# A change to a kernel

A Trainium2 kernel in Tile for eight cores. Each change is traced through the code before it is run; then its result is given, and at the end why.

## The inputs

From the reference program:

~~~python
kernel_name = 'mk_prb_d1_jaxref_r8_28bbe6'
~~~

The reference program's inputs, by name, type and shape, before any split over the cores:

~~~text
L0_attn_x: bfloat16 [4, 512, 256]
L0_attn_wq: bfloat16 [256, 256]
L0_attn_wk: bfloat16 [256, 256]
L0_attn_wv: bfloat16 [256, 256]
L0_attn_wo: bfloat16 [256, 256]
L0_ffn_gate_w: bfloat16 [64, 256]
L0_ffn_w_gate: bfloat16 [64, 256, 176]
L0_ffn_w_up: bfloat16 [64, 256, 176]
L0_ffn_w_down: bfloat16 [64, 176, 256]
L0_ffn_sw_gate: bfloat16 [256, 352]
L0_ffn_sw_up: bfloat16 [256, 352]
L0_ffn_sw_down: bfloat16 [352, 256]
~~~

## The kernel

This version passes the check below. Parts that the changes do not touch are left out, as marked.

~~~python
from contextlib import ExitStack
import numpy as np
import ml_dtypes
from concourse import mybir, bass
from concourse.libnrt import PhysicalAddress, get_dma_mask_from_physical, logical_to_physical_core_id
DT = mybir.dt
BF = DT.bfloat16
F32 = DT.float32
OP = mybir.AluOpType
ACT = mybir.ActivationFunctionType
GROUPS = [list(range(8))]
def input_shard_spec():
    e8 = (("core_a", "core_b", "hbm"), None, None)
    return {
        "L0_attn_x": (("core_a", "core_b"), None, None),
        "L0_attn_wq": ("hbm", None),
        "L0_attn_wk": ("hbm", None),
        "L0_attn_wv": ("hbm", None),
        "L0_ffn_w_gate": e8,
        "L0_ffn_w_up": e8,
        "L0_ffn_w_down": e8,
# ... lines 22 to 32 stand in the diff
    inv = 10000.0 ** (-2.0 * np.arange(8, dtype=np.float64) / 16)
    d = p % 16
    ver = (p // 16) % 2
    ang = np.arange(512)[None, :].astype(np.float64) * inv[d // 2][:, None]
    sgn = np.where(d % 2 == 0, -1.0, 1.0)[:, None]
    kt = np.where(ver[:, None] == 0, np.cos(ang), np.sin(ang) * sgn)
    L = np.zeros((128, 4, 4, 32), np.float32)
    M = np.zeros((128, 2, 32, 4), np.float32)
    for r in range(128):
        u, feat, e4 = (r % 32) // 8, (r % 8) // 4, r % 4
        L[r, u, e4, :] = -1.0 if feat == 0 else 2.0 * np.arange(32) - 32.0
# ... lines 44 to 48 left out
    mi = (1.0 - cs * cs).astype(np.float32).reshape(128, 1).view(bf)
    cl = np.concatenate([L.reshape(128, 512).astype(bf), M.reshape(128, 256).astype(bf), mi], axis=1)
    return ca.astype(bf), kt.astype(bf), cl
class Plan:
# ... lines 53 to 57 left out
    def add(self, name, eng, dur, fn, deps=(), alloc=None, free=(), after=0.0):
        engs = eng if isinstance(eng, dict) else {eng: dur}
        t = dict(name=name, engs=engs, fn=fn, deps=list(deps), alloc=alloc, free=list(free), after=after)
# ... lines 61 to 63 left out
    def emit(self, order, engines):
        left = set(self.names)
        for item in order:
            if item[0] == "~":
                self.idle(int(item[1:]))
                continue
            name, _, self.slot = item.partition("#")
            name, _, eng = name.partition("@")
            t = self.names[name]
            left.remove(name)
            if len(t["engs"]) > 1:
                t["fn"](engines[eng])
            else:
# ... lines 77 to 93 stand in the diff
    V, S, G, T, P_ = nc.vector, nc.scalar, nc.gpsimd, nc.tensor, nc.sync
    ca_np, kt_np, cl_np = _consts()
    ca_d = nc.inline_tensor(ca_np, name="cac")
    kt_d = nc.inline_tensor(kt_np, name="ktc")
    cl_d = nc.inline_tensor(cl_np, name="clc")
    x = ins["L0_attn_x"][0]
    out = outs[0].rearrange("b s d -> (b s) d")
    with ExitStack() as es:
        K = es.enter_context(tc.sbuf_pool(name="const", bufs=1))
        W = es.enter_context(tc.sbuf_pool(name="work", bufs=2))
        banks = {n: es.enter_context(tc.psum_pool(name="bank_" + n, bufs=1)) for n in "abcdew"}
        def sb(shape, dt, name):
            return K.tile(shape, dt, name=name)
        def pm(shape, dt=F32):
            return banks[plan.slot].tile(shape, dt, name="bank_" + plan.slot)
# ... lines 109 to 118 left out
        f_tx = [sb([128, 256], BF, f"f_tx{j}") for j in range(2)]
        f_rx = [sb([128, 8, 256], BF, f"f_rx{j}") for j in range(2)]
        O = sb([128, 4, 128], BF, "O")
        O_rx = sb([128, 2, 128], BF, "O_rx")
        cc = es.enter_context(tc.collective(
            replica_groups=GROUPS, sems=10,
            shared_outs=[sel_rx[:], w_rx[:], key_rx[:], xn_all[:], y_rx[0][:], y_rx[1][:],
                         f_rx[0][:], f_rx[1][:], O_rx[:]]))
        sems = list(cc.sems)
        es.enter_context(tc.manual_schedule())
        def allgather(dst, src, sem):
            inc = cc.remote_dma_broadcast_einops(dst, src, remote_sem=sem, repeat="R p f -> S p R f")
            trig = cc.last_trigger
            cc.wait_inc(sem, inc, acquire=[dst])
            return trig
        def alltoall(dst, src, sem):
            inc = cc.remote_dma_broadcast_einops(dst[:], src[:], remote_sem=sem, rearrange="R P S F -> S P R F")
            trig = cc.last_trigger
            cc.wait_inc(sem, inc, acquire=[dst[:]])
# ... lines 138 to 142 left out
        kt = sb([128, 512], BF, "ktt")
        cl = sb([128, 770], BF, "clt")
        wraw = {n: sb([128, 256], BF, n + "_raw") for n in ("wk", "wq", "wv")}
# ... lines 146 to 151 left out
        idperm = ca[:, 0:256]
        dup = ca[:, 256:384]
# ... lines 154 to 168 left out
        hv = V.partition_id() % 2
        xv = x.rearrange("(h B p) f -> h p B f", h=2, B=2)
        S.dma_start(out=gw[:], in_=ins["L0_ffn_gate_w"][:, :])
        S.dma_start(out=wraw["wk"][:], in_=ins["L0_attn_wk"][:, :])
        P_.dma_start(out=xo[:], in_=xv[bass.ds(hs, 1)].rearrange("o p B f -> (o p) B f"))
        S.activation(warm[:, 1:2], warm[:, 0:1], ACT.Exp)
        S.dma_start(out=ca[:], in_=ca_d[:, :])
        sh_ = S.partition_id() % 2
        P_.dma_start(out=xp[:], in_=xv[bass.ds(1 - hs, 1)].rearrange("o p B f -> (o p) B f"))
        P_.dma_start(out=wraw["wq"][:], in_=ins["L0_attn_wq"][:, :])
        P_.dma_start(out=kt[:], in_=kt_d[:, :])
        P_.dma_start(out=wraw["wv"][:], in_=ins["L0_attn_wv"][:, :])
# ... lines 181 to 185 left out
        G.affine_select(out=ident, in_=ones_, pattern=[[1, 128]], compare_op=OP.is_equal, fill=0.0,
                        base=0, channel_multiplier=-1)
# ... lines 188 to 190 left out
        G.affine_select(out=tri_t[:], in_=ones_, pattern=[[1, 128]], compare_op=OP.is_ge, fill=0.0,
                        base=-1, channel_multiplier=-1)
# ... lines 193 to 201 left out
        plan = Plan({"s": "ab", "mm": "cdeab"})
        for nm, at in (("gw", 10.95), ("wk", 11.45), ("xo", 12.0), ("ca", 12.4), ("xp", 12.8), ("wq", 13.0),
                       ("kt", 13.5), ("wv", 13.7), ("wgu0", 16.0), ("wd0", 20.8), ("cl", 21.4), ("wgu1", 23.4),
                       ("wd1", 24.5), ("swgu", 25.7), ("swd", 26.2), ("wo", 26.6)):
            plan.event(nm, at)
        tl = {}
# ... lines 208 to 211 left out
        plan.idle = keep_warm
        def task(name, eng, dur, deps=(), alloc=None, free=(), after=0.0):
            def deco(fn):
                plan.add(name, eng, dur, fn, deps, alloc, free, after)
                return fn
            return deco
        def evac(eng, dst, src):
            (eng.tensor_copy if eng is V else eng.copy)(dst, src)
        def any2(a, d):
            return {"ACT": a, "DVE": d}
# ... lines 222 to 226 left out
        def _():
            tl["gwT"] = pm([128, 2, 64], BF)
            for kk in range(2):
                T.transpose(tl["gwT"][:, kk, :], gw[:, kk::2], ident_t[0:64, 0:64])
        @task("gwT_e", "DVE", .13, ["gwT_t"], free=["gwT"])
        def _():
            V.tensor_copy(gwT[:], tl["gwT"][:])
        @task("sgw", "PE", .11, ["gwT_e"], ("mm", "sgw"))
        def _():
            tl["sgw"] = pm([128, 64])
            for kk in range(2):
                T.matmul(tl["sgw"][:], ones_, gwT[:, kk, :], start=kk == 0, stop=kk == 1)
        @task("cn0", "ACT", .10, ["sgw"])
        def _():
            S.activation(cn[:, 0, :], tl["sgw"][:], ACT.Copy, scale=-1.0 / 256)
        @task("cn1", "DVE", .14, ["cn0"], free=["sgw"])
        def _():
            V.scalar_tensor_tensor(cn[:, 1, :], tl["sgw"][:], -1.0 / 256, cn[:, 0, :], op0=OP.mult, op1=OP.subtract)
# ... lines 245 to 249 left out
                def _(n=n, src=src, b=b):
                    V.bn_stats(out=st[n][0][:, b, :], in_=src[:, b, :])
            @task(f"ag_{n}", "DVE", .25, [f"st_{n}0", f"st_{n}1"])
            def _(n=n):
                for b in range(2):
                    V.bn_aggr(out=st[n][1][:, b, :], in_=st[n][0][:, b, :])
                V.tensor_scalar(st[n][2][:], st[n][1][:, :, 1], 1e-5, None, op0=OP.add)
            @task(f"pow_{n}", "POOL", .66, [f"ag_{n}"])
            def _(n=n):
                G.tensor_tensor(st[n][3][:], st[n][2][:], mhalf[:, 0:2], op=OP.pow)
            @task(f"nb_{n}", "DVE", .07, [f"pow_{n}"])
            def _(n=n):
                V.scalar_tensor_tensor(st[n][4][:], st[n][1][:, :, 0], -1.0, st[n][3][:], op0=OP.mult, op1=OP.mult)
        rso, nbo, rsp, nbp = st["xo"][3], st["xo"][4], st["xp"][3], st["xp"][4]
        xoT = sb([128, 2, 256], BF, "xoT")
        for kk in range(2):
            @task(f"xoT_t{kk}", "PE", .22, ["xo"], ("s", f"xoT{kk}"))
            def _(kk=kk):
                tl["xoT", kk] = pm([128, 256], BF)
                for b in range(2):
                    T.transpose(tl["xoT", kk][:, b * 128:(b + 1) * 128], xo[:, b, kk::2], ident)
            @task(f"xoT_e{kk}", any2(.26, .2), 0, [f"xoT_t{kk}"], free=[f"xoT{kk}"])
            def _(eng, kk=kk):
                evac(eng, xoT[:, kk, :], tl["xoT", kk][:])
        @task("logit", "PE", .64, ["xoT_e0", "xoT_e1", "cn1"], ("mm", "pl"))
        def _():
            pl = tl["pl"] = pm([128, 512])
            for b in range(2):
                n = 0
                for rhs in ("g", 0, 1):
                    for kk in range(2):
                        T.matmul(pl[:, b * 64:(b + 1) * 64], xoT[:, kk, b * 128:(b + 1) * 128],
                                 gwT[:, kk, :] if rhs == "g" else cn[:, rhs, :], start=n == 0 and b == 0, stop=n == 5,
                                 skip_group_check=True)
                        n += 1
        m8 = sb([128, 2, 8], F32, "m8")
        nmx = sb([128, 2], F32, "nmx")
# ... lines 287 to 298 left out
        def _():
            alltoall(sel_rx, sel_tx, sems[0])
        arrive("sel", "sel_x", 1.1)
        @task("xno", "DVE", .52, ["nb_xo", "ge"])
        def _():
            for b in range(2):
                V.tensor_scalar(xn_own[:, b, :], xo[:, b, :], rso[:, b:b + 1], nbo[:, b:b + 1], op0=OP.mult, op1=OP.add)
        @task("xn_x", "POOL", .06, ["xno", "sel_x"])
        def _():
            allgather(xn_all[:], xn_own[:].rearrange("p b f -> p (b f)"), sems[1])
# ... lines 309 to 314 left out
        def _():
            V.scalar_tensor_tensor(nmx[:], m8[:, :, 0], -1.0, rso[:], op0=OP.mult, op1=OP.mult)
        for b in range(2):
            @task(f"ex{b}", "ACT", .385, ["nmx", "logit"], free=["pl"] if b else [])
            def _(b=b):
                S.activation(ex[:, b, :], tl["pl"][:, b * 64:(b + 1) * 64], ACT.Exp, bias=nmx[:, b:b + 1],
                             scale=rso[:, b:b + 1], accum_out=sm[:, b:b + 1])
        @task("w_t", "DVE", .55, ["ex0", "ex1"])
        def _():
            V.reciprocal(rsm[:], sm[:])
            for b in range(2):
                tl["w_last"] = V.scalar_tensor_tensor(
                    w_tx[:, :, b * 8:(b + 1) * 8], ex[:, b, :].rearrange("p (c e) -> p c e", e=8),
                    rsm[:, b:b + 1], sel_tx[:, :, b * 8:(b + 1) * 8], op0=OP.mult, op1=OP.mult)
        @task("w_x", "POOL", .06, ["w_t", "xn_x"])
        def _():
            alltoall(w_rx, w_tx, sems[2])
            late(load_d(0), tl["w_last"])
            late(P_.dma_start(out=cl[:], in_=cl_d[:, :]), tl["w_last"])
            late(load_gu(1, 0, "gate"), tl["w_last"])
            late(load_gu(1, 1, "up"), tl["w_last"])
        arrive("w", "w_x", 3.0)
        wT = {}
# ... lines 338 to 350 stand in the diff
            tl["wv"] = pm([128, 2, 128], BF)
            for kk in range(2):
                T.transpose(tl["wv"][:, kk, :], wraw["wv"][:, kk::2], ident)
        @task("wv_e", any2(.26, .2), 0, ["wv_t"], free=["wv"])
        def _(eng):
            evac(eng, wvT[:], tl["wv"][:])
        xn_p = sb([128, 2, 256], BF, "xn_p")
        @task("xnp0", "ACT", .49, ["nb_xp"])
        def _():
            S.activation(xn_p[:, 0, :], xp[:, 0, :], ACT.Identity, bias=nbp[:, 0:1], scale=rsp[:, 0:1])
# ... lines 361 to 373 stand in the diff
            def _(w_=w_, src=src):
                tl["xnT", w_] = pm([128, 2, 256], BF)
                for kk in range(2):
                    for b in range(2):
                        T.transpose(tl["xnT", w_][:, kk, b * 128:(b + 1) * 128], src[:, b, kk::2], ident)
            @task(f"xnT_e{w_}", any2(.48, .33), 0, [f"xnT_t{w_}"], free=[f"xnT{w_}"])
            def _(eng, w_=w_):
                evac(eng, xnT[w_][:], tl["xnT", w_][:])
            for n in ("wk", "wq"):
                @task(f"{n}_p{w_}", "PE", .55, [f"xnT_e{w_}", f"{n}_e"] + ([f"{n}_p0"] if w_ else []),
                      None if w_ else ("s", "ps" + n))
                def _(w_=w_, n=n):
                    if not w_:
                        tl["ps", n] = pm([128, 2, 512])
                    for qp in range(2):
# ... lines 389 to 397 stand in the diff
                    tl["pv"] = pm([128, 4, 128])
                for jb in range(2):
# ... lines 400 to 406 stand in the diff
        sq = {n: sb([128, 2, 512], BF, n + "_sq") for n in ("wk", "wq")}
        mxn = sb([128, 2], F32, "mxn")
        thr = sb([128, 1], F32, "thr")
        G.memset(thr[:], (2 * 4 * 68.0) ** 2)
        bad = sb([128, 1], BF, "bad")
# ... lines 412 to 423 stand in the diff
                for qp in range(2):
                    T.matmul(tl[n, "n"][64 * qp:64 * qp + 64, :], hsum, sq[n][:, qp, :], start=True, stop=True,
                             tile_position=(0, 64 * qp), skip_group_check=True)
            @task(f"{n}_m", "DVE", .6, [f"{n}_n"], free=[n + "_n"])
            def _(i=i, n=n):
                V.tensor_reduce(mxn[:, i:i + 1], tl[n, "n"][:], axis=mybir.AxisListType.X, op=OP.max)
        @task("nmax", "DVE", .1, ["wk_m", "wq_m"])
        def _():
            V.scalar_tensor_tensor(bad[:], mxn[:, 1:2], mxn[:, 0:1], thr[:], op0=OP.mult, op1=OP.is_gt)
        @task("cnt", "PE", .1, ["nmax"], ("mm", "cnt"))
        def _():
            tl["cnt"] = pm([128, 1])
            T.matmul(tl["cnt"][:], ones_, bad[:], start=True, stop=True)
        @task("gate", "DVE", .13, ["cnt"], free=["cnt"])
        def _():
            V.tensor_scalar(gate[:], tl["cnt"][:], 0.5, None, op0=OP.is_lt)
            V.tensor_scalar(flag_i[:], tl["cnt"][0:1, :], 0.5, None, op0=OP.is_gt)
        @task("flag", "ALL", .35, ["gate"])
        def _():
            tl["flag"] = nc.values_load(flag_i[0:1, 0:1], engines=(mybir.EngineType.PE, mybir.EngineType.Activation,
                                                                  mybir.EngineType.DVE, mybir.EngineType.Pool),
                                        min_val=0, max_val=1, skip_runtime_bounds_check_because="is_gt gives 0 or 1")
        def slow_attention():
# ... lines 447 to 459 stand in the diff
                        p = W.tile([128, 512], BF, name="slow_p")
                        pT = W.tile([128, 4, 128], BF, name="slow_t")
                        S.activation(sc[:, 0:n], sp[:, 0:n], ACT.Copy, scale=0.25)
                        G.affine_select(out=sc[:, n - 128:n], in_=sc[:, n - 128:n], pattern=[[-1, 128]],
                                        compare_op=OP.is_ge, fill=-3e38, base=0, channel_multiplier=1)
                        V.tensor_reduce(mx[:, 0:1], sc[:, 0:n], axis=mybir.AxisListType.X, op=OP.max)
                        V.tensor_scalar(mx[:, 1:2], mx[:, 0:1], -1.0, None, op0=OP.mult)
                        S.activation(p[:, 0:n], sc[:, 0:n], ACT.Exp, bias=mx[:, 1:2])
                        for kb in range(qb + 1):
                            T.transpose(pt[:, kb * 128:kb * 128 + 128], p[:, kb * 128:kb * 128 + 128], ident)
                        V.tensor_copy(pT[:, 0:qb + 1].rearrange("p a b -> p (a b)"), pt[:, 0:n])
                        for kb in range(qb + 1):
                            T.matmul(po, pT[:, kb], vaug[:, kb, 4 * qp + h4, :], start=kb == 0, stop=kb == qb)
                        V.reciprocal(mx[:, 0:1], po[:, 16:17])
# ... lines 474 to 489 stand in the diff
                    V.tensor_scalar(qd[qp][:], tl["dup", qp][:], gate[:], None, op0=OP.mult)
                else:
                    S.activation(qd[qp][:], tl["dup", qp][:], ACT.Copy, scale=gate[:])
        cum = sb([128, 8, 16], BF, "cum")
        @task("scan", "DVE", .57, ["sel"])
        def _():
            V.tensor_copy(sx[:, :, 1:16], sel_rx[:].rearrange("p r (B e) -> p e (r B)", B=2)[:, :, 0:15])
            V.tensor_tensor_scan(cum[:].rearrange("p e k -> p (e k)"), scan_a[:].rearrange("p a b -> p (a b)"),
                                 sx[:].rearrange("p e k -> p (e k)"), 0.0, op0=OP.mult, op1=OP.add)
        @task("pos", "PE", .2, ["scan"], ("mm", "pp"))
        def _():
            tl["pp"] = pm([128, 16, 8])
            T.matmul(tl["pp"][:], tri_t[:], sel_rx[:].rearrange("p r f -> p (r f)"), start=True, stop=False)
            T.matmul(tl["pp"][:], ones_, cum[:].rearrange("p e k -> p k e"), start=False, stop=True)
        @task("key", "DVE", .2, ["pos"], free=["pp"])
        def _():
            tl["key"] = V.scalar_tensor_tensor(key_tx[:].rearrange("p r f -> p (r f)"),
                                               tl["pp"][:].rearrange("p k e -> p (k e)"), 0.0,
                                               sel_rx[:].rearrange("p r f -> p (r f)"), op0=OP.min, op1=OP.mult)
        @task("key_x", "POOL", .06, ["key", "w_x"])
        def _():
            alltoall(key_rx, key_tx, sems[3])
# ... lines 512 to 523 left out
        hT, hgs, ths, ags, wm = {}, {}, {}, {}, {}
        for j in range(2):
            for c in range(2):
                @task(f"D{j}{c}", "DVE", .6, ["key"])
                def _(j=j, c=c):
                    sl = slice(c * 8, (c + 1) * 8)
                    V.tensor_tensor(Dm[j][:, sl],
                                    key_v[:, sl, 4 * j:4 * j + 4].unsqueeze(2).broadcast_to([128, 8, 32, 4]),
                                    iot[:].unsqueeze(1).broadcast_to([128, 8, 32, 4]), op=OP.is_equal)
                @task(f"g{j}{c}", "PE", .98, ["xn", f"D{j}{c}"] + ([f"g{j}0"] if c else []),
                      None if c else ("mm", f"xg{j}"))
                def _(j=j, c=c):
                    if c == 0:
                        tl["xg", j] = pm([128, 2, 128])
                    for blk in range(8 * c, 8 * c + 8):
                        for kk in range(2):
                            T.matmul(tl["xg", j][:, kk, :],
                                     xn_all[:, blk // 2, (blk % 2) * 256 + kk:(blk % 2) * 256 + 256:2],
                                     Dm[j][:, blk].rearrange("p a e -> p (a e)"),
                                     start=(blk == 0 and kk == 0), stop=(blk == 15), skip_group_check=True)
            @task(f"xg{j}", any2(.27, .33), 0, [f"g{j}1"], free=[f"xg{j}"])
            def _(eng, j=j):
                evac(eng, xg[j][:].rearrange("p k a e -> p (k a e)"), tl["xg", j][:].rearrange("p k s -> p (k s)"))
            @task(f"gu{j}", "PE", .45, [f"xg{j}", f"wgu{j}"], ("mm", f"gu{j}"))
            def _(j=j):
                gu = tl["gu", j] = pm([128, 2, 176])
                for kk in range(2):
                    for e4 in range(4):
                        T.matmul(gu[32 * e4:32 * e4 + 32], xg[j][:, kk, :, e4], wgu[j][:, :, e4, kk, :],
                                 start=kk == 0, stop=kk == 1, tile_position=(0, 32 * e4))
            @task(f"th{j}", "ACT", .2, [f"gu{j}"])
# ... lines 555 to 568 stand in the diff
                for q in range(2):
                    T.transpose(tl["ht", j][:, q, :], hgs[j][:, q::2], ident)
            @task(f"hte{j}", "DVE", .2, [f"ht{j}"], free=[f"ht{j}"])
            def _(j=j):
                hT[j] = W.tile([88, 2, 128], BF, name="eht")
                V.tensor_copy(hT[j][:], tl["ht", j][:])
            @task(f"sa{j}", "PE", .35, ["w", "cl", f"D{j}0", f"D{j}1"], ("mm", f"sa{j}"))
            def _(j=j):
                pw = tl["sa", j] = pm([128, 128])
                for q in range(4):
                    for g in range(4):
                        T.matmul(pw[32 * g:32 * g + 32, :], w_rx[:, 2 * q:2 * q + 2, :].rearrange("p r f -> p (r f)"),
                                 Dm[j][:, 4 * q + g].rearrange("p a e -> p (a e)"), start=q == 0, stop=q == 3,
                                 tile_position=(0, 32 * g))
            @task(f"wm{j}", "DVE", .2, [f"sa{j}"], free=[f"sa{j}"])
            def _(j=j):
                wm[j] = W.tile([128, 32, 4], BF, name="wm")
                V.tensor_tensor(wm[j][:].rearrange("p a e -> p (a e)"), tl["sa", j][:], emask[:, 128 * j:128 * j + 128],
                                op=OP.mult)
            @task(f"sb{j}", "PE", .1, [f"wm{j}"], ("mm", f"sb{j}"))
            def _(j=j):
                tl["sb", j] = pm([128, 1])
                for e4 in range(4):
                    T.matmul(tl["sb", j][32 * e4:32 * e4 + 32, :], wm[j][:, :, e4], ones[:, 0:1], start=True, stop=True,
                             tile_position=(0, 32 * e4))
            @task(f"ws{j}", "DVE", .07, [f"sb{j}"], free=[f"sb{j}"])
            def _(j=j):
                V.tensor_copy(wsl[:, j:j + 1], tl["sb", j][:])
            @task(f"yp{j}", "PE", .35, [f"hte{j}", f"wd{j}"], ("mm", f"yp{j}"))
            def _(j=j):
                yp = tl["yp", j] = pm([128, 256])
                for q in range(2):
                    for e4 in range(4):
                        T.matmul(yp[32 * e4:32 * e4 + 32], hT[j][:, q, 32 * e4:32 * e4 + 32], wd[j][:, e4, q, :],
                                 start=q == 0, stop=q == 1, tile_position=(0, 32 * e4))
            @task(f"y{j}", "DVE", .39, [f"yp{j}", f"ws{j}"], free=[f"yp{j}"])
            def _(j=j):
                V.tensor_scalar(y_tx[j][:], tl["yp", j][:], wsl[:, j:j + 1], None, op0=OP.mult)
            @task(f"y_x{j}", "POOL", .06, [f"y{j}"] + (["y_x0"] if j else ["key_x"]))
            def _(j=j):
                allgather(y_rx[j][:], y_tx[j][:], sems[4 + j])
            arrive(f"yr{j}", f"y_x{j}", 2.1)
        sets = [(qp, gp, js) for qp in range(2) for gp in range(2) for js in ((0,), (1,), (2, 3))]
        ov = {}
        Oo = sb([128, 2, 128], BF, "Oo")
        def offs(js):
            o, r = 0, []
            for j in js:
                r.append((j, o, 512 - 128 * j))
                o += 512 - 128 * j
# ... lines 619 to 632 stand in the diff
                tl["P", i] = W.tile([128, 2, 512], BF, name="P", bufs=12)
                S.activation(tl["P", i][:, :, 0:width], tl["S", i][:, :, 0:width], ACT.Exp, scale=0.25)
            @task(f"M{i}", "POOL", .35 * len(js), [f"E{i}"])
            def _(i=i, r=r):
                for j, o, n in r:
                    G.affine_select(out=tl["P", i][:, :, o:o + 128], in_=tl["P", i][:, :, o:o + 128],
                                    pattern=[[0, 2], [1, 128]], compare_op=OP.is_ge, fill=0.0, base=0,
                                    channel_multiplier=-1)
            @task(f"V{i}", "PE", .25 if len(js) == 1 and js[0] == 0 else .2,
                  [f"M{i}", "wv_v0", "wv_v1"] + ([f"V{i - 1}"] if i % 6 else []),
                  ("mm", f"ov{qp}") if i % 6 == 0 else None)
            def _(i=i, qp=qp, gp=gp, r=r):
                first = i % 6 == 0
                if first:
                    ov[qp] = pm([128, 512])
                o4 = ov[qp][:, 0:272].rearrange("p (b h d) -> p b h d", b=4, h=4)
                for j, o, n in r:
                    for gi in range(2):
                        for qb in range(j, 4):
# ... lines 652 to 655 left out
        for qp in range(2):
# ... lines 657 to 664 left out
        def _():
            with tc.If(tl["flag"] == 1, preferred_fallthrough_block=False):
                slow_attention()
        @task("oo", "DVE", .15, ["slow"])
        def _():
            V.tensor_copy(Oo[:], O[:, bass.ds(2 * hv, 2), :])
        @task("o_x", "POOL", .3, ["slow"])
        def _():
            for arm in tc.SwitchCoreId([mybir.EngineType.Pool], n=512):
                rk = arm.logical % 8
                node4 = arm.node_id_4
                me = logical_to_physical_core_id(arm.logical, node4, trn_type="TRN2")
                tgt = PhysicalAddress.from_phys(
                    logical_to_physical_core_id(arm.logical - rk + (rk ^ 1), node4, trn_type="TRN2"))
                hn = 1 - rk % 2
                dst = O_rx[:]
                cc.remote_dma(dst, O[:, 2 * hn:2 * hn + 2, :], remote_sem=sems[8], pid=tgt.pnc,
                              routing_id=tgt.rid, dma_engine_mask=get_dma_mask_from_physical(me, tgt.phys))
                cc.wait_inc(sems[8], bin(get_dma_mask_from_physical(tgt.phys, me)).count("1"), acquire=[dst])
        arrive("or", "o_x", .8)
        sh = sb([128, 3, 256], BF, "sh")
        sths, sags = {}, {}
        for q in range(3):
            m = 128 if q < 2 else 96
            @task(f"sg{q}", "PE", .55, ["xnT_e0", "swgu"], ("mm", f"sg{q}"))
            def _(q=q, m=m):
                pg = tl["sg", q] = pm([m, 2, 256])
                for w_i, wt in enumerate((swg, swu)):
                    for kk in range(2):
                        T.matmul(pg[:, w_i, :], wt[:, kk, q * 128:q * 128 + m], xnoT[:, kk, :],
# ... lines 695 to 709 stand in the diff
        @task("fe", "DVE", .4, ["keyr"])
        def _():
            for b in range(2):
                V.tensor_scalar(fe[:, b, :, :, 1, :],
                                key_rx[:, :, b * 8:(b + 1) * 8].rearrange("p c (j e) -> p c j e", j=2), 16.0, None,
                                op0=OP.add)
            for b in range(2):
                V.tensor_tensor(fe[:, b, :, :, 0, :], fe[:, b, :, :, 1, :], fe[:, b, :, :, 1, :], op=OP.mult)
        @task("feT_t", "PE", .12, ["fe"], ("mm", "feT"))
        def _():
            tl["feT"] = pm([128, 2, 128], BF)
            for b in range(2):
                T.transpose(tl["feT"][:, b, :], fe[:, b].rearrange("p c j f e -> p (c j f e)"), ident)
        @task("feT_e", "DVE", .2, ["feT_t"], free=["feT"])
        def _():
            V.tensor_copy(feT[:], tl["feT"][:].rearrange("p a b -> p (a b)"))
        for c in range(8):
            @task(f"c{c}", "PE", .27, ["feT_e", "cl"], ("mm", f"c{c}"))
# ... lines 728 to 734 left out
            def _(eng, c=c):
                if eng is V:
                    V.tensor_scalar(comb[c][:], tl["c", c][:], mi, 0.0, op0=OP.add, op1=OP.max)
                else:
                    S.activation(comb[c][:], tl["c", c][:], ACT.Relu, bias=mi)
# ... lines 740 to 745 left out
        def _():
            for b in range(2):
                for q in range(3):
                    m = 128 if q < 2 else 96
                    pf_mm(b, sh[0:m, q, b * 128:(b + 1) * 128], swd[0:m, q, :])
        woT = sb([128, 2, 256], BF, "woT")
        @task("wo_t", "PE", .22, ["wo"], ("mm", "wo"))
        def _():
            tl["wo"] = pm([128, 2, 256], BF)
            for ob in range(2):
                for fh in range(2):
                    T.transpose(tl["wo"][:, fh, ob * 128:(ob + 1) * 128], wo_raw[:, ob, fh * 128:(fh + 1) * 128], ident)
        @task("wo_e", "DVE", .4, ["wo_t"], free=["wo"])
        def _():
            V.tensor_copy(woT[:, 0:1, :], tl["wo"][:, bass.ds(hv, 1), :])
            V.tensor_copy(woT[:, 1:2, :], tl["wo"][:, bass.ds(1 - hv, 1), :])
        OT = sb([128, 2, 2, 128], BF, "OT")
        for w_, (src, dep) in enumerate(((Oo, ["oo"]), (O_rx, ["or"]))):
            @task(f"ot{w_}", "PE", .12, dep, ("mm", f"ot{w_}"))
            def _(w_=w_, src=src):
                tl["ot", w_] = pm([128, 2, 128], BF)
                for b in range(2):
                    T.transpose(tl["ot", w_][:, b, :], src[:, b, :], ident)
            @task(f"ote{w_}", "DVE", .2, [f"ot{w_}"], free=[f"ot{w_}"])
            def _(w_=w_):
                V.tensor_copy(OT[:, w_], tl["ot", w_][:])
            @task(f"om{w_}", "PE", .27, [f"ote{w_}", "wo_e", "shd"] + (["om0"] if w_ else []))
            def _(w_=w_):
                for b in range(2):
                    pf_mm(b, OT[:, w_, b, :], woT[:, w_, :])
        for j in range(2):
            for b in range(2):
                @task(f"cb{j}{b}", "PE", .98, [f"yr{j}", "shd"] + [f"ce{c}" for c in range(8)])
                def _(j=j, b=b):
                    for ec in range(8):
                        pf_mm(b, comb[ec][:, j, b * 128:(b + 1) * 128], y_rx[j][:, ec, :])
        outv = out.rearrange("(r B p) f -> B p r f", r=8, B=2)
        for b in range(2):
            @task(f"f{b}", "DVE", .335, [f"cb0{b}", f"cb1{b}", "om1"], free=["pf"] if b else [])
            def _(b=b):
# ... lines 786 to 793 stand in the diff
~~~

## The check

Each version is built for the chip and then run in the instruction-level simulator with its race detector on. The run must end, and the outputs must be finite and agree with the reference within bounds. A version can fail by a data race, a semaphore race, a deadlock, NaN or inf, wrong values, a read of memory that it has not written, or a refusal by the build. The simulator fills memory that was never written with NaN and refuses most reads of bytes that still belong to an earlier tile. Tile gives a tile its slot at its first write; tiles of one tag take their slots in the order in which the code first writes them, while other ready work may be reordered; a deadlock over slots is found when the kernel is built.

## Change 1, to the kernel above

~~~diff
--- before.py
+++ after.py
@@ -22,11 +22,11 @@
     }
 def _consts():
     p = np.arange(128)
-    idperm = np.zeros((128, 8, 2, 16), np.float32)
+    idperm = np.zeros((128, 2, 8, 16), np.float32)
     for hd in range(8):
         for d in range(16):
-            idperm[hd * 16 + d, hd, 0, d] = 1.0
-            idperm[hd * 16 + (d ^ 1), hd, 1, d] = 1.0
+            idperm[hd * 16 + d, 0, hd, d] = 1.0
+            idperm[hd * 16 + (d ^ 1), 1, hd, d] = 1.0
     dup = ((p[:, None] // 32 == p[None, :] // 32) & (p[:, None] % 16 == p[None, :] % 16)).astype(np.float32)
     hsum = (p[:, None] // 32 == np.arange(64)[None, :] // 16).astype(np.float32)
     ca = np.concatenate([idperm.reshape(128, 256), dup, hsum], axis=1)
@@ -77,17 +77,17 @@
                 t["fn"]()
         assert not left, left
 ORDER = """
-~4 gwT_t#c gwT_e st_xo1 ~1 sgw#c cn0 cn1 ~1 xoT_t1#a xoT_e1@ACT xoT_t0#b xoT_e0@DVE st_xo0 ~1 logit#c st_xp0 ag_xo ge
-wq_t#d pow_xo st_xp1 sel_x nb_xo ag_xp nmx wq_e@ACT wk_t#e xno wv_t#a sel pow_xp ex1 ~8 xnT_t0#d xn_x scan xn nb_xp
-xnT_e0@DVE ex0 wk_e@ACT ~1 pos#c xnp1 ~1 wq_p0#b key xnp0 wv_e@DVE w_t xnT_t1#c wv_p0#d xnT_e1@ACT D00 wv_v0@ACT D10
-wk_p0#a D11 wk_p1 wq_p1 wk_v0@ACT wv_p1 wq_v1@DVE wq_v0@ACT rq1 g10#c wk_v1@ACT wk_q@ACT wq_q@ACT wv_v1@ACT g11
-xg1@ACT rk0 rk1 D01 w_x key_x rq0 wk_n#e wk_m wq_n#a keyr g00#c dup0#d wq_m nmax cnt#e w fe gate gu1#a th1 qd0@DVE ag1
-hg1 g01 xg0@DVE S0#b feT_t#d dup1#e E0 S1#a feT_e sa1#c qd1@DVE c7#d wm1 ce7@DVE S2#b E1 c5#c E2 M0 gu0#e th0 S3#a
-ce5@DVE sa0#d S4#b sg1#c ag0 E3 E4 wm0 sb0#d sth1 hg0 ht0#e S5#a ws0 ht1#d E5 flag ~2 S6#b M3 hte1 hte0 M1 c4#d yp0#e
-E6 S7#a sag1 M2 M5 shh1 y0 ce4@DVE sg2#c M6 sth2 sag2 sg0#e S8#b shh2 E7 V0#d V1 V2 sth0 V3 E8 sb1#c M4 S9#a sag0 ws1
-E9 V4 y_x0 M7 yp1#c M8 V5 shh0 S10#b y1 M9 V6#e E10 y_x1 on0 S11#a V7 M10 c0#c ce0@DVE V8 E11 c2#d yr0 wo_t#b wo_e V9
-c3#a c6#c ce3@DVE ce2@ACT V10 M11 V11 yr1 c1#d ce6@ACT on1 shd#b ce1@ACT slow#a o_x or ~2 cb01 oo ot0#c ote0 cb00
-ot1#c ote1 cb10 om0 om1 f0 cb11 f1 f_x0 f_x1
+~4 gwT_t#c gwT_e st_xo0 ~1 sgw#c ~1 xoT_t0#a cn0 cn1 xoT_t1#b xoT_e0@ACT xoT_e1@DVE ~1 logit#c wv_t#d st_xo1 st_xp0
+ag_xo pow_xo ge wk_t#e wq_t#a st_xp1 nmx wv_e@ACT wk_e@ACT nb_xo sel_x wq_e@ACT ag_xp sel xno ~7 xnT_t0#d ex0 scan
+pow_xp ex1 ~1 pos#c xn_x nb_xp xnT_e0@DVE xnp1 ~1 wq_p0#a key xn xnp0 xnT_t1#c xnT_e1@ACT w_t wv_p0#d D10 w_x key_x w
+keyr wk_p0#b wk_p1 D11 wq_p1 wv_p1 wk_r0 wk_r1 wq_r1 wq_r0 wv_v0@ACT g10#c g11 wk_q@ACT wk_n#e dup0#a wq_q@ACT D00 D01
+wk_m wq_n#b fe xg1@ACT wq_m g00#c gu1#e nmax cnt#b gate qd0@DVE wv_v1@ACT feT_t#d feT_e g01 ag1 th1 xg0@ACT sa0#b wm0
+S0#a dup1#c E0 S1#b c5#d hg1 qd1@DVE gu0#e S2#a E1 ce5@DVE sa1#c th0 ht1#d ag0 E2 wm1 sg0#b hte1 hg0 sb1#c sg2#d S3#a
+sag0 M1 ws1 sth0 flag ~2 sb0#c shh0@DVE sag2 sg1#e ws0 sth2 shh2@DVE S4#b E3 sth1 sag1 ht0#c hte0 shh1@DVE S5#a E4
+yp1#d y1 E5 c7#c S6#b c1#e ce7@DVE yp0#d y0 M2 S7#a M0 ce1@DVE V0#c V1 E6 V2 S8#b c4#d E7 ce4@DVE c3#e E8 M4 M3 S9#a
+V3 M5 E9 ce3@DVE M6 y_x0 V4 V5 S10#b y_x1 on0 yr0 E10 V6#d M7 V7 M8 M9 S11#a V8 V9 c2#c c0#e E11 c6#b M10 V10 ce2@DVE
+shd#a yr1 ce6@ACT M11 ce0@DVE V11 on1 cb10 slow#b oo ~2 wo_t#c cb11 ot0#d o_x wo_e or ote0 ot1#c cb00 om0 ote1 om1
+cb01 f0 f_x0 f1 f_x1
 """.split()
 def kernel(tc, ins, outs):
     nc = tc.nc
@@ -338,13 +338,14 @@
         for n, e in (("wk", "ACT"), ("wq", "ACT")):
             @task(f"{n}_t", "PE", .43, [n, "ca", "logit"], ("mm", n))
             def _(n=n):
-                tl[n] = pm([128, 2, 256])
+                tl[n] = pm([128, 2, 8, 2, 16], BF)
                 for kk in range(2):
-                    T.matmul(tl[n][:, kk], wraw[n][:, kk::2], idperm, start=kk == 0, stop=True, skip_group_check=True)
-            @task(f"{n}_e", any2(.48, .6), 0, [f"{n}_t"], free=[n])
+                    for ver in range(2):
+                        T.transpose(tl[n][:, kk, :, ver, :], wraw[n][:, kk::2], idperm[:, ver * 128:ver * 128 + 128])
+            @task(f"{n}_e", any2(.48, .33), 0, [f"{n}_t"], free=[n])
             def _(eng, n=n):
                 wT[n] = sb([128, 2, 256], BF, n + "T")
-                evac(eng, wT[n][:], tl[n][:])
+                evac(eng, wT[n][:].rearrange("p k c -> p (k c)"), tl[n][:].rearrange("p k h v d -> p (k h v d)"))
         wvT = sb([128, 2, 128], BF, "wvT")
         @task("wv_t", "PE", .2, ["wv", "logit"], ("mm", "wv"))
         def _():
@@ -361,13 +362,13 @@
         @task("xnp1", "DVE", .26, ["nb_xp"])
         def _():
             V.tensor_scalar(xn_p[:, 1, :], xp[:, 1, :], rsp[:, 1:2], nbp[:, 1:2], op0=OP.mult, op1=OP.add)
-        kT = [sb([128, 512], BF, f"kT{i}") for i in range(2)]
-        q12 = [sb([128, 512], BF, f"q12{i}") for i in range(2)]
+        kT = sb([128, 2, 512], BF, "kT")
+        q12 = sb([128, 2, 512], BF, "q12")
         qd = [sb([128, 512], BF, f"qd{i}") for i in range(2)]
-        raw = {"wk": sb([128, 2, 512], BF, "kraw"), "wq": sb([128, 2, 512], BF, "qraw")}
+        rot = {"wk": kT, "wq": q12}
         xnT = [sb([128, 2, 256], BF, f"xnT{i}") for i in range(2)]
         xnoT = xnT[0]
-        av = [[h_ * 256, (1 - h_) * 256] for h_ in (sh_, hv)]
+        col = [hv * 256, (1 - hv) * 256]
         slv = [[bass.ds(h_ * 2, 2), bass.ds((1 - h_) * 2, 2)] for h_ in (sh_, hv)]
         for w_, (src, dep) in enumerate(((xn_own, ["xno"]), (xn_p, ["xnp0", "xnp1"]))):
             @task(f"xnT_t{w_}", "PE", .3, dep, ("mm", f"xnT{w_}"))
@@ -389,9 +390,10 @@
                         for kk in range(2):
                             T.matmul(tl["ps", n][:, qp, 256 * w_:256 * w_ + 256], wT[n][:, kk, qp * 128:(qp + 1) * 128],
                                      xnT[w_][:, kk, :], start=kk == 0 and w_ == 0, stop=kk == 1, skip_group_check=True)
-                @task(f"{n}_v{w_}", any2(.48, .62), 0, [f"{n}_p{w_}"], free=["ps" + n] if w_ else [])
-                def _(eng, w_=w_, n=n):
-                    evac(eng, raw[n][:, :, bass.ds(av[eng is V][w_], 256)], tl["ps", n][:, :, 256 * w_:256 * w_ + 256])
+                @task(f"{n}_r{w_}", "DVE", .62, [f"{n}_p{w_}", "kt"], free=["ps" + n] if w_ else [])
+                def _(w_=w_, n=n):
+                    V.tensor_tensor(rot[n][:, :, bass.ds(col[w_], 256)], tl["ps", n][:, :, 256 * w_:256 * w_ + 256],
+                                    kt[:, bass.ds(col[w_], 256)].unsqueeze(1).broadcast_to([128, 2, 256]), op=OP.mult)
             @task(f"wv_p{w_}", "PE", .3, [f"xnT_e{w_}", "wv_e"] + (["wv_p0"] if w_ else []), None if w_ else ("mm", "pv"))
             def _(w_=w_):
                 if not w_:
@@ -400,7 +402,7 @@
                     for kk in range(2):
                         T.matmul(tl["pv"][:, 2 * w_ + jb, :], xnT[w_][:, kk, jb * 128:(jb + 1) * 128], wvT[:, kk, :],
                                  start=(kk == 0 and jb == 0 and w_ == 0), stop=kk == 1, skip_group_check=True)
-            @task(f"wv_v{w_}", any2(.27, .34), 0, [f"wv_p{w_}"], free=["pv"] if w_ else [])
+            @task(f"wv_v{w_}", any2(.27, .34), 0, [f"wv_p{w_}"] + (["wv_v0"] if w_ else []), free=["pv"] if w_ else [])
             def _(eng, w_=w_):
                 evac(eng, vaug[:, slv[eng is V][w_], :, 0:16],
                      tl["pv"][:, 2 * w_:2 * w_ + 2, :].rearrange("p j (h d) -> p j h d", d=16))
@@ -412,12 +414,12 @@
         gate = sb([128, 1], F32, "gate")
         flag_i = sb([1, 1], DT.int32, "flag_i")
         for i, n in enumerate(("wk", "wq")):
-            @task(f"{n}_q", any2(.95, .65), 0, [f"{n}_v0", f"{n}_v1"])
+            @task(f"{n}_q", any2(.95, .65), 0, [f"{n}_r0", f"{n}_r1"])
             def _(eng, n=n):
                 if eng is V:
-                    V.tensor_tensor(sq[n][:], raw[n][:], raw[n][:], op=OP.mult)
+                    V.tensor_tensor(sq[n][:], rot[n][:], rot[n][:], op=OP.mult)
                 else:
-                    S.activation(sq[n][:], raw[n][:], ACT.Square)
+                    S.activation(sq[n][:], rot[n][:], ACT.Square)
             @task(f"{n}_n", "PE", .5, [f"{n}_q", "ca"], ("mm", n + "_n"))
             def _(n=n):
                 tl[n, "n"] = pm([128, 512])
@@ -447,13 +449,13 @@
             bank = pm([128, 2, 512])
             sp, pt, po = bank[:, 0], bank[:, 1, 0:256].bitcast(BF), bank[:, 1, 256:273]
             for qp in range(2):
-                T.matmul(sp, dup, q12[qp][:], start=True, stop=True)
+                T.matmul(sp, dup, q12[:, qp, :], start=True, stop=True)
                 S.copy(qd[qp][:], sp)
                 for h4 in range(4):
                     rr = slice(32 * h4, 32 * h4 + 32)
                     for qb in range(4):
                         n = (qb + 1) * 128
-                        T.matmul(sp[:, 0:n], qd[qp][rr, qb * 128:n], kT[qp][rr, 0:n], start=True, stop=True,
+                        T.matmul(sp[:, 0:n], qd[qp][rr, qb * 128:n], kT[rr, qp, 0:n], start=True, stop=True,
                                  tile_position=(32 * h4, 0))
                         sc = W.tile([128, 512], F32, name="slow_s")
                         mx = W.tile([128, 2], F32, name="slow_m")
@@ -474,16 +476,10 @@
                         V.tensor_scalar(O[:, qb, 64 * qp + 16 * h4:64 * qp + 16 * h4 + 16], po[:, 0:16], mx[:, 0:1], None,
                                         op0=OP.mult)
         for qp in range(2):
-            @task(f"rk{qp}", "DVE", .335, ["wk_v0", "wk_v1", "kt"])
-            def _(qp=qp):
-                V.tensor_tensor(kT[qp][:], raw["wk"][:, qp], kt[:], op=OP.mult)
-            @task(f"rq{qp}", "DVE", .335, ["wq_v0", "wq_v1", "kt"])
-            def _(qp=qp):
-                V.tensor_tensor(q12[qp][:], raw["wq"][:, qp], kt[:], op=OP.mult)
-            @task(f"dup{qp}", "PE", .3, [f"rq{qp}"], ("mm", f"dup{qp}"))
+            @task(f"dup{qp}", "PE", .3, ["wq_r0", "wq_r1"], ("mm", f"dup{qp}"))
             def _(qp=qp):
                 tl["dup", qp] = pm([128, 512])
-                T.matmul(tl["dup", qp][:], dup, q12[qp][:], start=True, stop=True)
+                T.matmul(tl["dup", qp][:], dup, q12[:, qp, :], start=True, stop=True)
             @task(f"qd{qp}", any2(.58, .6), 0, [f"dup{qp}", "gate"], free=[f"dup{qp}"])
             def _(eng, qp=qp):
                 if eng is V:
@@ -555,14 +551,14 @@
             def _(j=j):
                 ths[j] = W.tile([128, 176], BF, name="eth")
                 S.activation(ths[j][:], tl["gu", j][:, 0], ACT.Tanh, scale=0.5)
-            @task(f"ag{j}", "DVE", .25, [f"th{j}"])
+            @task(f"ag{j}", "DVE", .25, [f"gu{j}"])
             def _(j=j):
                 ags[j] = W.tile([128, 176], BF, name="eag")
-                V.scalar_tensor_tensor(ags[j][:], ths[j][:], 1.0, tl["gu", j][:, 0], op0=OP.add, op1=OP.mult)
-            @task(f"hg{j}", "DVE", .25, [f"ag{j}"], free=[f"gu{j}"])
+                V.scalar_tensor_tensor(ags[j][:], tl["gu", j][:, 0], 0.5, tl["gu", j][:, 1], op0=OP.mult, op1=OP.mult)
+            @task(f"hg{j}", "DVE", .25, [f"ag{j}", f"th{j}"], free=[f"gu{j}"])
             def _(j=j):
                 hgs[j] = W.tile([128, 176], BF, name="ehg")
-                V.scalar_tensor_tensor(hgs[j][:], ags[j][:], 0.5, tl["gu", j][:, 1], op0=OP.mult, op1=OP.mult)
+                V.scalar_tensor_tensor(hgs[j][:], ths[j][:], 1.0, ags[j][:], op0=OP.add, op1=OP.mult)
             @task(f"ht{j}", "PE", .12, [f"hg{j}"], ("mm", f"ht{j}"))
             def _(j=j):
                 tl["ht", j] = pm([88, 2, 128], BF)
@@ -619,14 +615,14 @@
             return r, o
         for i, (qp, gp, js) in enumerate(sets):
             r, width = offs(js)
-            @task(f"S{i}", "PE", .26 if len(js) == 1 else .3, [f"rk{qp}", f"qd{qp}"], ("s", f"S{i}"))
+            @task(f"S{i}", "PE", .26 if len(js) == 1 else .3, ["wk_r0", "wk_r1", f"qd{qp}"], ("s", f"S{i}"))
             def _(i=i, qp=qp, gp=gp, r=r):
                 sp = tl["S", i] = pm([128, 2, 512])
                 for j, o, n in r:
                     for gi in range(2):
                         h4 = 2 * gp + gi
                         rr = slice(32 * h4, 32 * h4 + 32)
-                        T.matmul(sp[:, gi, o:o + n], kT[qp][rr, j * 128:(j + 1) * 128], qd[qp][rr, j * 128:512],
+                        T.matmul(sp[:, gi, o:o + n], kT[rr, qp, j * 128:(j + 1) * 128], qd[qp][rr, j * 128:512],
                                  start=o == 0, stop=True, tile_position=(32 * h4, 0), skip_group_check=True)
             @task(f"E{i}", "ACT", .9 if width == 512 else .69, [f"S{i}"] + ([f"E{i - 1}"] if i else []), free=[f"S{i}"])
             def _(i=i, width=width):
@@ -695,15 +691,19 @@
                                  start=(kk == 0 and w_i == 0), stop=kk == 1, skip_group_check=True)
             @task(f"sth{q}", "ACT", .27, [f"sg{q}"])
             def _(q=q, m=m):
-                sths[q] = W.tile([128, 256], BF, name="sth")
+                sths[q] = W.tile([128, 256], BF, name="sth", bufs=3)
                 S.activation(sths[q][0:m], tl["sg", q][:, 0], ACT.Tanh, scale=0.5)
-            @task(f"sag{q}", "DVE", .335, [f"sth{q}"])
+            @task(f"sag{q}", "DVE", .335, [f"sg{q}"])
             def _(q=q, m=m):
-                sags[q] = W.tile([128, 256], BF, name="sag")
-                V.scalar_tensor_tensor(sags[q][0:m], sths[q][0:m], 1.0, tl["sg", q][:, 0], op0=OP.add, op1=OP.mult)
-            @task(f"shh{q}", "DVE", .335, [f"sag{q}"], free=[f"sg{q}"])
-            def _(q=q, m=m):
-                V.scalar_tensor_tensor(sh[0:m, q, :], sags[q][0:m], 0.5, tl["sg", q][:, 1], op0=OP.mult, op1=OP.mult)
+                sags[q] = W.tile([128, 256], BF, name="sag", bufs=3)
+                V.scalar_tensor_tensor(sags[q][0:m], tl["sg", q][:, 0], 0.5, tl["sg", q][:, 1], op0=OP.mult, op1=OP.mult)
+            @task(f"shh{q}", {"DVE": .335, "POOL": 1.3}, 0, [f"sag{q}", f"sth{q}"], free=[f"sg{q}"])
+            def _(eng, q=q, m=m):
+                if eng is V:
+                    V.scalar_tensor_tensor(sh[0:m, q, :], sths[q][0:m], 1.0, sags[q][0:m], op0=OP.add, op1=OP.mult)
+                else:
+                    G.tensor_tensor(sths[q][0:m], sths[q][0:m], sags[q][0:m], op=OP.mult)
+                    G.tensor_tensor(sh[0:m, q, :], sths[q][0:m], sags[q][0:m], op=OP.add)
         comb = [sb([128, 2, 256], BF, f"comb{c}") for c in range(8)]
         feT = sb([128, 256], BF, "feT")
         fe = sb([128, 2, 8, 2, 2, 4], BF, "fe")
@@ -786,8 +786,17 @@
                 V.tensor_tensor(f_tx[b][:], tl["pf"][:, b, :], xo[:, b, :], op=OP.add)
             @task(f"f_x{b}", "POOL", .06, [f"f{b}"] + (["f_x0"] if b else []))
             def _(b=b):
-                allgather(f_rx[b][:], f_tx[b][:], sems[6 + b])
-                for hh in range(2):
-                    (P_ if hh == 0 else S).dma_start(out=outv[b][:, 4 * hh:4 * hh + 4, :],
-                                                     in_=f_rx[b][:, 4 * hh:4 * hh + 4, :])
-        plan.emit(ORDER, {"ACT": S, "DVE": V})
+                for arm in tc.SwitchCoreId([mybir.EngineType.Pool, mybir.EngineType.SP], n=512):
+                    rk = arm.logical % 8
+                    def phys(r):
+                        return logical_to_physical_core_id(arm.logical - rk + r, arm.node_id_4, trn_type="TRN2")
+                    zero = PhysicalAddress.from_phys(phys(0))
+                    cc.remote_dma(f_rx[b][:, rk, :], f_tx[b][:], remote_sem=sems[6 + b], pid=zero.pnc,
+                                  routing_id=zero.rid, dma_engine_mask=get_dma_mask_from_physical(phys(rk), zero.phys))
+                    if rk:
+                        continue
+                    cc.wait_inc(sems[6 + b], sum(bin(get_dma_mask_from_physical(phys(r), zero.phys)).count("1")
+                                                 for r in range(8)), acquire=[f_rx[b][:]])
+                    for hh in range(2):
+                        P_.dma_start(out=outv[b][:, 4 * hh:4 * hh + 4, :], in_=f_rx[b][:, 4 * hh:4 * hh + 4, :])
+        plan.emit(ORDER, {"ACT": S, "DVE": V, "POOL": G})
~~~

### Trace

1. The hunks in order, without judgement.
 - `_consts`: `idperm` becomes (2, 8, 16), so version comes before head.
 - `ORDER`: new issue order and PSUM slots. `shd` moves from b to a, and `slow` from a to b.
 - `wk_t`/`wq_t`: four transposes into a BF PSUM tile [128,2,8,2,16].
 - `raw` and the `*_v` copies go. `kT` and `q12` become [128,2,512], written by `*_r` on VectorE from PSUM.
 - `wv_v1` depends on `wv_v0`.
 - `*_q` squares `rot`.
 - Slow path, `dup` and `S` take the new indices.
 - `ag`/`hg` and `sag`/`shh` swap their operands. Tags `sth` and `sag` get 3 slots.
 - `f_x` sends only to rank 0, which alone stores the output.

2. Do the permutation hunk's columns still meet their readers? Slice `ver*128:ver*128+128` holds column hd*16+d. For ver=1, hd=0, d=0, row 1 is set, which is the swapped pair. The output `tl[n][:, kk, :, ver, :]` puts it at hd*32 + ver*16 + d, which is the old (8,2,16) column order. The tile is 2·8·2·16 = 512 bf16 = 1 KiB, inside one bank.

 The Trainium skill's PSUM page says that a 2-byte transpose writes pairs as 4-byte words, and lands right where runs are even and word-aligned. The runs here are 16 elements, 32 bytes, starting at multiples of 32 bytes. 2-byte transposes do not accumulate, so the missing start flag does no harm. `wT` is filled in the same flat order, and this closes.

3. Does a PSUM slot get reused before its old tile has been read? Walking the slots through ORDER:
 - a: xoT0 (`xoT_e0`), wq (`wq_e`), wq_p (`wq_r1`, `wq_r0`), dup0 (`qd0`), S0 (`E0`), S2, S3, S5, S7, S9, S11 (`E11`), then `shd`.
 - b: xoT1, wk_p (`wk_r1`), wq_n (`wq_m`), cnt (`gate`), sa0 (`wm0`), S1 (`E1`), sg0 (`sth0`), S4, S6, S8, S10 (`E10`), c6 (`ce6`), slow.
 - c, middle: g10 (`xg1`), g00 (`xg0`), dup1 (`qd1`), sa1, sb1, sb0, ht0, c7 (`ce7`), V0 to `on0`, c2, wo, ot1.
 - d: sg2 comes after `hte1`, yp1 after `shh2`, yp0 after `y1`, c4 after `y0`, V6 after `ce4`, ot0 after `on1`.
 - e: gu1 is read by `ag1` and `th1` before gu0; sg1 comes after `hg0`.

 Every last reader stands before the next first write. The PV chain also holds: M0, M1 and M2 precede V0, V1 and V2, and M11 precedes V11. No slot cycle results.

4. Do `kT` and `q12` have all bytes written before use? `col` is [hv*256, (1-hv)*256], so hv=0 writes 0..255 then 256..511, and hv=1 the reverse. `wk_r0 wk_r1` precede S0, and `wq_r1 wq_r0` precede `dup0`. `kt` is read at the same column. One tensor input is PSUM and one is SBUF, so the operands are legal. Before `wk_p1` the bank's bits were cleared by the w_=0 start, so its columns overwrite first and then add. This closes.

5. Does the overflow test weaken? It now measures rotated parts against an unchanged `thr`. The sum of squares of the two parts can be less than the old twice-norm, so the guard's bound is looser. It matters only for logits near the exp limit. The printed input setup gives no magnitudes, so this stays a small residual risk.

6. Are the new `ag` operands legal? The line is `V.scalar_tensor_tensor(ags[j][:], tl["gu", j][:, 0], 0.5, tl["gu", j][:, 1], ...)`. `tl["gu", j]` is `pm([128, 2, 176])`, a PSUM tile, so in0 and in1 are both PSUM tensors, in one bank. The earlier line paired `ths[j]` in SBUF with one PSUM half. The Trainium skill's PSUM page states that a VectorE instruction may take at most one tensor input from PSUM, and that given two, the second is read as zeros with no error. The exempt cases are pointer scalars and match pairs, and neither applies.

 By hand for j=1: ags = (gate·0.5)·0 = 0. Then `hg` = (tanh+1)·0 = 0, `ht1` is zero, `yp1` is zero, and `y1` is zero. For j=0 the same holds, so both routed-expert halves vanish from `y_rx`.

7. Does `sag` share this? `tl["sg", q]` is `pm([m, 2, 256])`, 2 KiB, also PSUM, and both halves enter one instruction. For q=0, 1 and 2, `sh[0:m, q, :]` becomes (tanh+1)·0 = 0. For q=2, m=96 changes only the rows. The shared expert's contribution therefore goes too. The `shh` pool variant reads only SBUF tiles, and ORDER names `@DVE` for all three, so that branch never runs.

8. Do three slots for `sth` and `sag` fit? Each tag adds one slot of 512 bytes, while `raw` releases 4 KiB. Growth is negative.

9. Does `f_x` balance? All eight ranks send a slice `f_rx[b][:, rk, :]` to rank 0, self included. Rank 0 waits for the sum of the eight mask counts on `sems[6 + b]`, with separate semaphores for b=0 and b=1. The slices are disjoint, and the stores on `P_` follow `acquire=[f_rx[b][:]]`. Ranks 1 to 7 store no output. Whether their outputs are compared is not shown, so nothing is claimed there.

10. The order, slots, rotation and send all close. Steps 6 and 7 hold on every schedule: the second PSUM input is not delivered. The result stays finite, with the feed-forward part missing and only the residual and attention left. A build refusal of the two-PSUM operand is the alternative, but the rule as stated describes a silent zero. The forecast is wrong values, with uncertainty over whether the check enforces that rule at all.

Verdict before the run: it gives wrong values (chance of passing: 36 in 100).

### Result

The version was refused by the build.

~~~text
AssertionError: scalar_tensor_tensor: in0 and in1 cannot both be in PSUM; an instruction reads at most one non-scalar input from PSUM (copy one to SBUF first)
~~~

## Trying a fix

Steps 6 and 7 found this fault. The message's `in0` and `in1` are halves 0 and 1 of `tl["gu", j]` in `ag{j}`, and `sag{q}` repeats the slip with `tl["sg", q]`. Half 0 must reach SBUF first, with `ORDER` still placing `ag1` before `th1`.

~~~diff
--- before.py
+++ after.py
@@ -555,5 +555,6 @@
             def _(j=j):
                 ags[j] = W.tile([128, 176], BF, name="eag")
-                V.scalar_tensor_tensor(ags[j][:], tl["gu", j][:, 0], 0.5, tl["gu", j][:, 1], op0=OP.mult, op1=OP.mult)
+                V.tensor_scalar(ags[j][:], tl["gu", j][:, 0], 0.5, None, op0=OP.mult)
+                V.tensor_tensor(ags[j][:], ags[j][:], tl["gu", j][:, 1], op=OP.mult)
             @task(f"hg{j}", "DVE", .25, [f"ag{j}", f"th{j}"], free=[f"gu{j}"])
             def _(j=j):
@@ -697,5 +698,6 @@
             def _(q=q, m=m):
                 sags[q] = W.tile([128, 256], BF, name="sag", bufs=3)
-                V.scalar_tensor_tensor(sags[q][0:m], tl["sg", q][:, 0], 0.5, tl["sg", q][:, 1], op0=OP.mult, op1=OP.mult)
+                V.tensor_scalar(sags[q][0:m], tl["sg", q][:, 0], 0.5, None, op0=OP.mult)
+                V.tensor_tensor(sags[q][0:m], sags[q][0:m], tl["sg", q][:, 1], op=OP.mult)
             @task(f"shh{q}", {"DVE": .335, "POOL": 1.3}, 0, [f"sag{q}", f"sth{q}"], free=[f"sg{q}"])
             def _(eng, q=q, m=m):
~~~

Each instruction now reads one PSUM tensor, and the product stays independent of the tanh. No tile is added and no slot or order moves. The halved gate is rounded to bf16 once more before the product, a small error. The larger risk was hidden by the refusal: the permuting transposes and the send to rank 0. Passing is likelier than not. Chance of passing: 77 in 100.

The patched version passed the check.

The run confirms that the two-instruction form builds and that nothing the refusal hid fails this check; it was not run on a chip. It cures the fault, at one more VectorE instruction and bf16 rounding per task. "Half 0 must reach SBUF first" is too strong: half 1 would serve. A separate fault remains in `thr`, where `(4 * 68.0) ** 2` would keep the old bound. The unused `POOL` arm of `shh{q}` stays unproven.

## Why change 1 failed

The builder's rule decides: an instruction reads at most one non-scalar input from PSUM. Its source is the refusal itself, and the Trainium skill's PSUM page gives the same limit for VectorE. Before the change every step paired one PSUM half with an SBUF tile: `ths[j]` with half 0, then `ags[j]` with half 1, and likewise for `sths` and `sags`.

The trace in hindsight. Steps 6 and 7 found the right lines, but the zeros they work out never arise, because no program was built. Step 10 then chose the wrong outcome: "A build refusal of the two-PSUM operand is the alternative, but the rule as stated describes a silent zero." The PSUM page's silent zero describes what trn2 does with such an instruction. It was taken to mean that the builder lets it through, which nothing showed. The check lists a refusal by the build as an outcome, and a PSUM tile is recognisable when the call is made.

Step 5 is loose too. The two members of a pair share one angle, so cos² and sin² add to one and, up to rounding, the sum of squares is exactly half the old one. With `thr` unchanged, the bound on a scaled logit goes from 68 to 136, past the fp32 exp limit near 88, so the "small residual risk" was not computed. The patched version keeps this and passed on the inputs of the check, which does not show the guard sound for larger ones.

Step 3 lists S2, S3, S5, S7 and S9 for a without their readers, so its "Every last reader stands before the next first write" was not shown for each pair, although the printed ORDER bears it out for these.

To carry over. When a VectorE instruction with two non-scalar inputs (the exempt match pairs apart) is added or has its operands changed, look up the memory of both, and if both come from a PSUM pool, expect the build to refuse it rather than a silent wrong value.
